# Attention row-maximum pass regrouped by query tile and key tile: scores of four heads per PSUM bank, reduced into a table of partial maxima that is then folded

A Trainium2 kernel in raw Bass, reviewed for correctness before it was run.

## The reference

~~~python
import numpy as np
import jax
import jax.numpy as jnp
def _softmax(x, axis=-1):
    return jax.nn.softmax(x, axis=axis)
def _gelu(x):
    return jax.nn.gelu(x, approximate=True)
def _silu(x):
    return jax.nn.silu(x)
def _sigmoid(x):
    return jax.nn.sigmoid(x)
def _layernorm(x, axis=-1, eps=1e-05):
    m = jnp.mean(x, axis=axis, keepdims=True)
    v = jnp.var(x, axis=axis, keepdims=True)
    return (x - m) / jnp.sqrt(v + eps)
def _scatter_add(tgt, idx, src, axis=0):
    return tgt.at[idx].add(src)
def _segment_sum(src, seg, n):
    return jax.ops.segment_sum(src, seg, n)
kernel_name = 'mk_macaron_d1_jaxref_r8_32f7de'
def setup_inputs(seed: int=0):
    np.random.seed(seed)
    _w = jnp.asarray
    def _L0_attn_setup():
        import jax, jax.numpy as jnp
        import numpy as np
        B, T, C = (2, 256, 128)
        NH = 16
        HD = C // NH
        def build_alibi_bias(n_head, max_len):
            slopes = jnp.arange(1, n_head + 1, dtype=jnp.float32) / n_head
            ar = jnp.arange(max_len, dtype=jnp.float32)
            return slopes[:, None, None] * (ar[None, None, :] - ar[None, :, None])
        key = jax.random.key(seed)
        ks = jax.random.split(key, 7)
        s = 0.02
        return {'x': jax.random.normal(ks[0], (B, T, C), dtype=jnp.float32), 'q_w': jax.random.normal(ks[1], (C, C), dtype=jnp.float32) * s, 'q_b': jnp.zeros((C,), dtype=jnp.float32), 'kv_w': jax.random.normal(ks[2], (C, 2 * C), dtype=jnp.float32) * s, 'kv_b': jnp.zeros((2 * C,), dtype=jnp.float32), 'o_w': jax.random.normal(ks[3], (C, C), dtype=jnp.float32) * s, 'o_b': jnp.zeros((C,), dtype=jnp.float32)}
    _L0_attn_in = _L0_attn_setup()
    def _L0_ffn_setup():
        import jax, jax.numpy as jnp
        import numpy as np
        from jax.scipy.linalg import expm
        B, S, D, E, K, NROT = (2, 256, 128, 8, 2, 3)
        EPS = 1e-05
        def _gelu(x):
            return jax.nn.gelu(x, approximate=False)
        def _forward(x, ln_gamma, ln_beta, abel_w, abel_b, moe_gate_w, moe_gate_b, ew1, eb1, ew2, eb2, gens, gc_w, gc_b):
            residual = x
            mu = jnp.mean(x, axis=-1, keepdims=True)
            var = jnp.mean((x - mu) ** 2, axis=-1, keepdims=True)
            xn = (x - mu) * jax.lax.rsqrt(var + EPS) * ln_gamma + ln_beta
            abel_out = _gelu(xn @ abel_w + abel_b)
            logits = xn @ moe_gate_w + moe_gate_b
            topw, topi = jax.lax.top_k(logits, K)
            topw = jax.nn.softmax(topw, axis=-1)
            w_dense = jnp.sum(jax.nn.one_hot(topi, E, dtype=xn.dtype) * topw[..., None], axis=-2)
            h = _gelu(jnp.einsum('bsd,edh->ebsh', xn, ew1) + eb1[:, None, None, :])
            eo = jnp.einsum('ebsh,ehd->ebsd', h, ew2) + eb2[:, None, None, :]
            moe_out = jnp.einsum('ebsd,bse->bsd', eo, w_dense)
            for i in range(NROT):
                moe_out = moe_out @ expm(gens[i])
            combined = jnp.concatenate([abel_out, moe_out], axis=-1)
            gate = jax.nn.sigmoid(combined @ gc_w + gc_b)
            mixed = abel_out * (1.0 - gate) + moe_out * gate
            return residual + mixed
        key = jax.random.key(seed)
        ks = jax.random.split(key, 16)
        sc = 0.02
        x = jax.random.normal(ks[0], (B, S, D), jnp.float32)
        ln_gamma = 1.0 + sc * jax.random.normal(ks[1], (D,), jnp.float32)
        ln_beta = sc * jax.random.normal(ks[2], (D,), jnp.float32)
        abel_w = sc * jax.random.normal(ks[3], (D, D), jnp.float32)
        abel_b = sc * jax.random.normal(ks[4], (D,), jnp.float32)
        moe_gate_w = sc * jax.random.normal(ks[5], (D, E), jnp.float32)
        moe_gate_b = sc * jax.random.normal(ks[6], (E,), jnp.float32)
        ew1 = sc * jax.random.normal(ks[7], (E, D, 2 * D), jnp.float32)
        eb1 = sc * jax.random.normal(ks[8], (E, 2 * D), jnp.float32)
        ew2 = sc * jax.random.normal(ks[9], (E, 2 * D, D), jnp.float32)
        eb2 = sc * jax.random.normal(ks[10], (E, D), jnp.float32)
        g = sc * jax.random.normal(ks[11], (NROT, D, D), jnp.float32)
        gens = 0.5 * (g - jnp.swapaxes(g, -1, -2))
        gc_w = sc * jax.random.normal(ks[12], (2 * D, 1), jnp.float32)
        gc_b = sc * jax.random.normal(ks[13], (1,), jnp.float32)
        return dict(x=x, ln_gamma=ln_gamma, ln_beta=ln_beta, abel_w=abel_w, abel_b=abel_b, moe_gate_w=moe_gate_w, moe_gate_b=moe_gate_b, ew1=ew1, eb1=eb1, ew2=ew2, eb2=eb2, gens=gens, gc_w=gc_w, gc_b=gc_b)
    _L0_ffn_in = _L0_ffn_setup()
    _d = {'L0_attn_x': _L0_attn_in['x'], 'L0_attn_q_w': _L0_attn_in['q_w'], 'L0_attn_q_b': _L0_attn_in['q_b'], 'L0_attn_kv_w': _L0_attn_in['kv_w'], 'L0_attn_kv_b': _L0_attn_in['kv_b'], 'L0_attn_o_w': _L0_attn_in['o_w'], 'L0_attn_o_b': _L0_attn_in['o_b'], 'L0_ffn_ln_gamma': _L0_ffn_in['ln_gamma'], 'L0_ffn_ln_beta': _L0_ffn_in['ln_beta'], 'L0_ffn_abel_w': _L0_ffn_in['abel_w'], 'L0_ffn_abel_b': _L0_ffn_in['abel_b'], 'L0_ffn_moe_gate_w': _L0_ffn_in['moe_gate_w'], 'L0_ffn_moe_gate_b': _L0_ffn_in['moe_gate_b'], 'L0_ffn_ew1': _L0_ffn_in['ew1'], 'L0_ffn_eb1': _L0_ffn_in['eb1'], 'L0_ffn_ew2': _L0_ffn_in['ew2'], 'L0_ffn_eb2': _L0_ffn_in['eb2'], 'L0_ffn_gens': _L0_ffn_in['gens'], 'L0_ffn_gc_w': _L0_ffn_in['gc_w'], 'L0_ffn_gc_b': _L0_ffn_in['gc_b']}
    _x0 = _d['L0_attn_x']
    _d['L0_attn_x'] = jax.random.normal(jax.random.fold_in(jax.random.key(seed), 1), (8, 512, 128), dtype=_x0.dtype)
    del _x0
    return _d
def reference(L0_attn_x, L0_attn_q_w, L0_attn_q_b, L0_attn_kv_w, L0_attn_kv_b, L0_attn_o_w, L0_attn_o_b, L0_ffn_ln_gamma, L0_ffn_ln_beta, L0_ffn_abel_w, L0_ffn_abel_b, L0_ffn_moe_gate_w, L0_ffn_moe_gate_b, L0_ffn_ew1, L0_ffn_eb1, L0_ffn_ew2, L0_ffn_eb2, L0_ffn_gens, L0_ffn_gc_w, L0_ffn_gc_b):
    def _L0_attn_ref(x, q_w, q_b, kv_w, kv_b, o_w, o_b):
        import jax, jax.numpy as jnp
        import numpy as np
        B, T, C = (2, 256, 128)
        NH = 16
        HD = C // NH
        def build_alibi_bias(n_head, max_len):
            slopes = jnp.arange(1, n_head + 1, dtype=jnp.float32) / n_head
            ar = jnp.arange(max_len, dtype=jnp.float32)
            return slopes[:, None, None] * (ar[None, None, :] - ar[None, :, None])
        Bx, Tx, Cx = x.shape
        q = (x @ q_w + q_b).reshape(Bx, Tx, NH, HD).transpose(0, 2, 1, 3)
        kv = (x @ kv_w + kv_b).reshape(Bx, Tx, 2, NH, HD).transpose(2, 0, 3, 1, 4)
        k, v = (kv[0], kv[1])
        att = jnp.einsum('bhqd,bhkd->bhqk', q, k) * (1.0 / np.sqrt(HD))
        att = att + build_alibi_bias(NH, Tx)[None]
        causal = jnp.tril(jnp.ones((Tx, Tx), dtype=bool))
        att = jnp.where(causal[None, None], att, -jnp.inf)
        att = jax.nn.softmax(att, axis=-1)
        y = jnp.einsum('bhqk,bhkd->bhqd', att, v)
        y = y.transpose(0, 2, 1, 3).reshape(Bx, Tx, Cx)
        return y @ o_w + o_b
    def _L0_ffn_ref(x, ln_gamma, ln_beta, abel_w, abel_b, moe_gate_w, moe_gate_b, ew1, eb1, ew2, eb2, gens, gc_w, gc_b):
        import jax, jax.numpy as jnp
        import numpy as np
        from jax.scipy.linalg import expm
        B, S, D, E, K, NROT = (2, 256, 128, 8, 2, 3)
        EPS = 1e-05
        def _gelu(x):
            return jax.nn.gelu(x, approximate=False)
        def _forward(x, ln_gamma, ln_beta, abel_w, abel_b, moe_gate_w, moe_gate_b, ew1, eb1, ew2, eb2, gens, gc_w, gc_b):
            residual = x
            mu = jnp.mean(x, axis=-1, keepdims=True)
            var = jnp.mean((x - mu) ** 2, axis=-1, keepdims=True)
            xn = (x - mu) * jax.lax.rsqrt(var + EPS) * ln_gamma + ln_beta
            abel_out = _gelu(xn @ abel_w + abel_b)
            logits = xn @ moe_gate_w + moe_gate_b
            topw, topi = jax.lax.top_k(logits, K)
            topw = jax.nn.softmax(topw, axis=-1)
            w_dense = jnp.sum(jax.nn.one_hot(topi, E, dtype=xn.dtype) * topw[..., None], axis=-2)
            h = _gelu(jnp.einsum('bsd,edh->ebsh', xn, ew1) + eb1[:, None, None, :])
            eo = jnp.einsum('ebsh,ehd->ebsd', h, ew2) + eb2[:, None, None, :]
            moe_out = jnp.einsum('ebsd,bse->bsd', eo, w_dense)
            for i in range(NROT):
                moe_out = moe_out @ expm(gens[i])
            combined = jnp.concatenate([abel_out, moe_out], axis=-1)
            gate = jax.nn.sigmoid(combined @ gc_w + gc_b)
            mixed = abel_out * (1.0 - gate) + moe_out * gate
            return residual + mixed
        return _forward(x, ln_gamma, ln_beta, abel_w, abel_b, moe_gate_w, moe_gate_b, ew1, eb1, ew2, eb2, gens, gc_w, gc_b)
    x = L0_attn_x
    x = x + 0.5 * _L0_ffn_ref(_layernorm(x, axis=-1), L0_ffn_ln_gamma, L0_ffn_ln_beta, L0_ffn_abel_w, L0_ffn_abel_b, L0_ffn_moe_gate_w, L0_ffn_moe_gate_b, L0_ffn_ew1, L0_ffn_eb1, L0_ffn_ew2, L0_ffn_eb2, L0_ffn_gens, L0_ffn_gc_w, L0_ffn_gc_b)
    x = x + _L0_attn_ref(_layernorm(x, axis=-1), L0_attn_q_w, L0_attn_q_b, L0_attn_kv_w, L0_attn_kv_b, L0_attn_o_w, L0_attn_o_b)
    x = x + 0.5 * _L0_ffn_ref(_layernorm(x, axis=-1), L0_ffn_ln_gamma, L0_ffn_ln_beta, L0_ffn_abel_w, L0_ffn_abel_b, L0_ffn_moe_gate_w, L0_ffn_moe_gate_b, L0_ffn_ew1, L0_ffn_eb1, L0_ffn_ew2, L0_ffn_eb2, L0_ffn_gens, L0_ffn_gc_w, L0_ffn_gc_b)
    return x
_drawn_inputs = setup_inputs
def setup_inputs(seed=0):
    import zlib
    import numpy as np
    out = dict(_drawn_inputs(seed))
    spreads = {'L0_attn_q_b': (0.0, 0.8), 'L0_attn_kv_b': (0.0, 0.529), 'L0_attn_o_b': (0.0, 0.1)}
    factors = {'L0_attn_q_w': 8.0,
     'L0_attn_kv_w': 3.245,
     'L0_ffn_ln_gamma': 8.0,
     'L0_ffn_ln_beta': 8.0,
     'L0_ffn_abel_b': 8.0,
     'L0_ffn_moe_gate_w': 7.639,
     'L0_ffn_moe_gate_b': 8.0,
     'L0_ffn_ew1': 7.527,
     'L0_ffn_eb1': 8.0,
     'L0_ffn_ew2': 7.393,
     'L0_ffn_eb2': 8.0,
     'L0_ffn_gens': 8.0,
     'L0_ffn_gc_w': 8.0}
    for name, (base, spread) in spreads.items():
        noise = np.random.default_rng([zlib.crc32(name.encode()), seed]).standard_normal(out[name].shape)
        drawn = base * np.exp(spread * noise) if base else spread * noise
        out[name] = jnp.asarray(drawn.astype(out[name].dtype))
    for name, factor in factors.items():
        out[name] = (out[name] * factor).astype(out[name].dtype)
    return out
~~~

## The kernel before

This version passed the check below.

Parts that the change does not touch are left out, as marked.

~~~python
from contextlib import ExitStack
import itertools
import numpy as np
import concourse.bass as bass
from concourse import mybir
FP32 = mybir.dt.float32
FP32R = mybir.dt.float32r
BF16 = mybir.dt.bfloat16
U32 = mybir.dt.uint32
I32 = mybir.dt.int32
ALU = mybir.AluOpType
ACT = mybir.ActivationFunctionType
AX = mybir.AxisListType
P = 128
BATCH, SEQ, D = 8, 512, 128
NT = SEQ // P
CH = BATCH
NH = 16
HD = D // NH
NG = 4
NQ = NH // NG
E = 8
HID = 2 * D
NJ = HID // P
NROT = 3
EPS = 1e-5
SCALE = HD ** -0.5
MASKED = -1e30
SQUARINGS = 18
TAYLOR = 11
SPLIT = (2, 6)
TILES = 2 * CH * NT + 2 * E
QUADS = TILES // NT
PAIRS = TILES // 2
SWITCH = tuple(2 * n + E // NT for n in SPLIT)
RUN_CHUNKS = [n for first in SPLIT for n in (first, CH - first)]
MOST_TILES = 2 * NT * max(RUN_CHUNKS) + E
REGION = CH * SEQ + P
ROW = D + 4
Z_WEIGHT, Z_PLACE = D, D + 1
SPARE = 2 * CH * SEQ
X_BUFS, Y_BUFS, W_BUFS, DEEP = 6, 5, 5, CH
X_TOP = 4
DVE_SUMS = [(1, c) for c in range(CH)]
POOL_SUMS = [(0, c) for c in range(CH)]
EARLY_LOADS = 3
BOUNDED = "counts of comparisons, at most the expert's or row's number, with a clamp at the last expert in the table"
KEY_PIECES = (NH // 2, NH // NG)
def x_slots():
    slots, used = {}, [0] * X_BUFS
    for layer in range(2):
        for q in range(QUADS):
            i = (q + X_TOP * layer) % X_BUFS
            used[i] += 1
            slots[layer, q] = i, used[i]
    return slots
X_SLOTS = x_slots()
FIXED = dict(powers=2 * SQUARINGS, expert_no=NT * E, tile_no=MOST_TILES, steps_of_p=NT * CH, earlier=(E + 1) * E, region=E,
             minus_half=CH * NT, pair_no=2 * CH * NT, three=P // 2, ones=P // 2, before=P // 2, less=2,
             mask_qk=P)
BLOCK = NQ * HD
ROW_MAX = 3 * BLOCK
ROW_BIAS = ROW_MAX + 2 * NQ
ROW_STEP = ROW_BIAS + 3 * NQ
STEP = 32
STEPS = P // STEP - 1
MASK_OPS = 3 * NQ // 2
Q_PARTS = (0, 0, 1)
K_PARTS = (0, 1, 0)
HALF = NG // 2
AT_STATS = 3
AT_OUT, AT_NORMALISE = (5, 7, 9, 11), (6, 8, 10, 12)
AT_Y_T, AT_Y, AT_OUT_PROJECT, AT_NORM, AT_ADD = 13, 14, 15, 14, 17
AT_X_T, AT_X_HIGH, AT_X_LOW = 16, 17, 18
AT_QK_PROJECT, AT_QK, AT_V_PROJECT, AT_V, AT_LOW = 20, 21, 22, 24, 26
AT_VALUES = (2, 4, 5, 7)
AT_MAXIMA, AT_MAX_T, AT_MAX = 34, 36, 36
AT_LAST_VALUES = (1, 1, 2, 3)
AT_LAST_O = 3
AT_G_STATS, AT_G_Z_T, AT_G_XN = 19, 27, 28
AT_G_LOGITS, AT_G_TOP, AT_G_ABEL, AT_G_TANH, AT_G_RANK, AT_G_PLACE = 30, 31, 31, 34, 35, 38
AT_C_TANH = 18
AT_TABLE = 4
UNITS = 10
N_UNITS = UNITS * NG
A_SLOTS, A_FIRST = 34, 3
PT_KB = (0, 640, 1024, 512)
PT_W = 1280
def units():
    for q in range(0, NQ, 2):
        yield "full", q
        yield "mixed", q
        yield "full", q + 1
        yield "mixed", q + 1
        yield "pair", q
def beside(slot):
    def until(n):
        return min(N_UNITS, A_FIRST + (N_UNITS - A_FIRST) * n // A_SLOTS)
    return range(until(slot) if slot else 0, until(slot + 1))
def early(item, last):
    return isinstance(item, int) and item <= last
class Steps:
    def __init__(self, sem, per):
        self.sem, self.per = sem, per
    def value(self, item, step=None):
        return item * self.per + (self.per if step is None else step)
class Run:
    def __init__(self, engine, steps, item):
# ... lines 109 to 119 left out
def macaron_block(nc, x, q_w, q_b, k_w, k_b, v_w, v_b, o_w, o_b, ln_gamma, ln_beta, abel_w, abel_b,
                  moe_gate_w, moe_gate_b, ew1, eb1, ew2, eb2, gens, gc_w, gc_b,
                  ident_c, bias_q_c, bias_k_c, fixed_c, spare_c, out):
    def dram_rows(name, counts):
        return [nc.dram_tensor(f"{name}{run}", (n, ROW), FP32, kind="Internal").ap() for run, n in enumerate(counts)]
    z_rows = dram_rows("z_rows", [(REGION + P) * E] * len(RUN_CHUNKS))
    y_rows = dram_rows("y_rows", [NT * P * SWITCH[0], NT * P * (QUADS - SWITCH[0])] + [SPARE + 2 * E * P] * 2)
    abel_in, abel_act = (nc.dram_tensor(n, (CH * SEQ, D), FP32, kind="Internal").ap() for n in ("abel_in", "abel_act"))
    bias_q_r, bias_k_r = (nc.dram_tensor(n, (p, a, SEQ), FP32R, kind="Internal").ap()
                          for n, p, a in (("bias_q_r", P - ROW_MAX, NG), ("bias_k_r", P, NQ)))
    ctx = ExitStack()
    with ctx:
        def sb(name, shape, dt=FP32):
            return ctx.enter_context(nc.sbuf_tensor(name, shape, dt))
        def bank(name, shape=(P, 512), dt=FP32):
            return ctx.enter_context(nc.psum_tensor(name, list(shape), dt))
        def sem(name):
            return ctx.enter_context(nc.semaphore(name))
        x_all = sb("x_all", [P, CH * NT, D])
        ident = sb("ident", [P, P])
        ident_bf = sb("ident_bf", [P, P], BF16)
        fixed = sb("fixed", [P, sum(FIXED.values())])
        starts = dict(zip(FIXED, itertools.accumulate(FIXED.values(), initial=0)))
        def of_fixed(name, dt=FP32):
            ap = fixed[:, starts[name]:starts[name] + FIXED[name]]
            return ap if dt == FP32 else ap.bitcast(dt)
        consts = of_fixed("powers")
        mask_qk = of_fixed("mask_qk", BF16).rearrange("p (a n) -> p a n", a=2)
        expert_no = of_fixed("expert_no").rearrange("p (t e) -> p t e", t=NT)
        tile_no, steps_of_p, region = of_fixed("tile_no"), of_fixed("steps_of_p"), of_fixed("region")
        earlier = of_fixed("earlier").rearrange("p (a b) -> p a b", b=E)
        halves_of = of_fixed("minus_half").rearrange("p (c t) -> p c t", c=CH)
        pair_no = of_fixed("pair_no", I32).rearrange("p (c k t) -> p c k t", c=CH, k=2)
        three_bf, ones_bf, before_bf = (of_fixed(n, BF16) for n in ("three", "ones", "before"))
        less = of_fixed("less")
        w1 = sb("w1", [P, E, HID])
        w2_rot = sb("w2_rot", [P, E, NJ, ROW])
        expert_bias = sb("expert_bias", [P, E, ROW], BF16)
        hidden_bias = sb("hidden_bias", [P, NJ, E])
        gate_w, gate_bias = sb("gate_w", [P, D + E]), sb("gate_bias", [P, D + E], BF16)
        W_Q, W_K, W_V = (i * D for i in range(3))
# ... lines 161 to 164 left out
        C_GAMMA, C_BETA, C_QB, C_KB, C_GCB, C_QBS, C_GCBH, C_TMP = range(8)
# ... lines 166 to 254 left out
        x_hi, x_lo, qs, ks = parts[:, 0, :], parts[:, 1, :], parts[:, 2:4, :], parts[:, 0:2, :]
        qT = [sb(f"qT{i}", [P, NG, SEQ], FP32R) for i in range(2)]
        with nc.sbuf_tensor("kZ0", [P, NH, SEQ], FP32R) as kZ_0, nc.sbuf_tensor("kZ1", [P, NH, SEQ], FP32R) as kZ_1:
            kZ = [kZ_0, kZ_1]
        beside_kZ = [sb(f"beside_kZ{i}", [P, NH * SEQ]) for i in range(2)]
        ab_all = [beside_kZ[1][:, (CH + c) * SEQ:(CH + c + 1) * SEQ].rearrange("p (t d) -> p t d", t=NT) for c in range(CH)]
        last_sums = [beside_kZ[0][:, c * 2 * NT * ROW:(c + 1) * 2 * NT * ROW].rearrange("p (t k n) -> p t k n", t=NT, k=2)
                     for c in range(CH - 1)] + [sums[:, :, :, :]]
        Z_SIZE = 2 * NT * ROW
        zz_0 = [beside_kZ[0][:, c * Z_SIZE:(c + 1) * Z_SIZE] for c in range(CH - 1)] + [beside_kZ[1][:, 0:Z_SIZE]]
        zz_0 = [z.rearrange("p (k t n) -> p k t n", k=2, t=NT) for z in zz_0]
        def zz(g):
            if g < CH:
                return zz_0[g]
            return zz_1 if g < 2 * CH - 2 else zz_0[g - 2 * CH + 2]
        def terms(layer, c):
            if layer == 0:
                return [(sums, ab_all[0]), (sums_1, ab_all[1])][c] if c < 2 else (sums, ab_next)
            return last_sums[c], ab_all[c]
        vA = [sb(f"vA{i}", [P, NT, NH, HD + 1]) for i in range(2)]
        mx = sb("mx", [P, NT, NQ, NG])
        mx_h = sb("mx_h", [P, NT, NQ, NG], FP32R)
        mx2 = sb("mx2", [P, NT, NQ, 2, NG])
        mT_zero = sb("mT_zero", [32 + 2 * NQ, SEQ], FP32R)
        mT, zeros_max = mT_zero[0:32, :], mT_zero[32:32 + 2 * NQ, :]
        v_next = sb("v_next", [P, SEQ])
        oT = sb("oT", [P, NG, SEQ])
        qs_first, ks_first = oT[:, 0:2, :].bitcast(FP32R), oT[:, 2:4, :].bitcast(FP32R)
        rden = [sb(f"rden{i}", [P, NG, NQ]) for i in range(2)]
        o_flat = oT[:, :, :].rearrange("p a b -> p (a b)")
        gen_sb, gen_T, pow2, rot, pow3_T = (
            o_flat[:, i * NROT * P:(i + 1) * NROT * P].rearrange("p (r n) -> p r n", r=NROT) for i in range(5))
        pair = bank("pair", (P, 2, 512))
        banks = [bank(f"bank{i}") for i in range(6)] + [pair[:, 0, :], pair[:, 1, :]]
        ps_x, ps_up, ps_y = banks[2:4], banks[0:2], banks[4:6]
        DA = D + E
# ... lines 291 to 293 left out
        def ps_rank(g):
            return banks[5] if g < CH else banks[7]
        ps_a, ps_b, ps_o, ps_m = [banks[0], banks[1], banks[4]], banks[2:4], banks[5], banks[6:8]
        NA = len(ps_a)
        ps_b_last = ps_b + ps_a[:2]
# ... lines 299 to 303 left out
        LOADS_W, LOADS_GATE = 11, 6
        ld_pool = sem("ld_pool")
        cst, att_cst = sem("cst"), sem("att_cst")
        ZEROED = 5
# ... lines 308 to 372 left out
        att_roots_ok = Steps(sem("att_roots_ok"), 1)
        x_transposed = Steps(sem("x_transposed"), 1)
        x_high_ok = Steps(sem("x_high_ok"), 1)
        x_low_ok = Steps(sem("x_low_ok"), 1)
        q_projected, k_projected, v_projected = Steps(sem("q_projected"), 1), Steps(sem("k_projected"), 1), Steps(sem("v_projected"), 1)
        q_out, k_out, q_high_ok, k_high_ok = (Steps(sem(n), 1) for n in ("q_out", "k_out", "q_high_ok", "k_high_ok"))
        v_next_ok = Steps(sem("v_next_ok"), 1)
        qk_split = Steps(sem("qk_split"), 2)
        v_placed = Steps(sem("v_placed"), 1)
        operands_in = [Steps(sem(f"operands_in{h}"), 16 * (3 + 3 * NQ + 1)) for h in range(2)]
        a_scores = Steps(sem("a_scores"), N_UNITS)
        reduced = Steps(sem("reduced"), N_UNITS)
        max_split = Steps(sem("max_split"), 3)
        max_transposed = Steps(sem("max_transposed"), 1)
        max_rows = Steps(sem("max_rows"), 1)
        max_in = Steps(sem("max_in"), 16)
        b_scores = Steps(sem("b_scores"), N_UNITS)
        exp_ok = Steps(sem("exp_ok"), N_UNITS)
        triangle_ok = Steps(sem("triangle_ok"), NG * MASK_OPS)
        passed_pool = sem("passed_pool")
        values_ok = Steps(sem("values_ok"), NG)
        o_out = Steps(sem("o_out"), NG)
        o_transposed = Steps(sem("o_transposed"), NT)
        y_normalised = Steps(sem("y_normalised"), 2 * NT)
        y_transposed = Steps(sem("y_transposed"), 1)
# ... lines 398 to 401 left out
        block = ctx.enter_context(nc.Block())
        def wait(engine, steps, item, step=None):
            engine.wait_ge(steps.sem, steps.value(item, step))
        def over_batches(engine, body):
            for b in range(BATCH):
                body(b, b % 2, b == 0, min(2, BATCH - 1 - b))
        def z_sent_up_to(engine, g):
            engine.wait_ge(z_sent[g % DEEP], 16 * 2 * NT * (g // DEEP + 1))
        def z_done(engine, g, step=None):
            if CH <= g < 2 * CH - 1:
                wait(engine, z_made, g - CH, None if step is None else (1 if step == 1 else 2))
            else:
                wait(engine, z_ok, min(g, CH), step)
# ... lines 415 to 419 left out
        def y_sent_up_to(engine, layer, q):
# ... lines 421 to 423 left out
            else:
                engine.wait_ge(y_sent[n % Y_BUFS], 16 * NT * len(range(n, QUADS - 1, -Y_BUFS)))
        def x_buffer(layer, q):
            return xg[X_SLOTS[layer, q][0]]
# ... lines 428 to 442 left out
        def operands(engine, b, u, h):
# ... lines 444 to 446 left out
            else:
                wait(engine, b_scores, b - 2, UNITS * HALF * (h + 1))
            wait(engine, qk_split, b)
            groups = slice(HALF * h, HALF * (h + 1))
            engine.dma_start(qT[u][ROW_MAX:ROW_MAX + 2 * NQ, groups, :].bitcast(FP32),
                         zeros_max.bitcast(FP32).unsqueeze(1)
                         .to_broadcast([2 * NQ, HALF, SEQ])).then_inc(operands_in[h].sem, 16)
            q_src, k_src = (qs_first, ks_first) if early(b, 0) else (qs, ks)
            rows_h = P // 2 * h
            for r in range(3):
                engine.dma_start(qT[u][BLOCK * r:BLOCK * (r + 1), groups, :].bitcast(FP32),
                             q_src[rows_h:rows_h + P // 2, Q_PARTS[r], :].bitcast(FP32)).then_inc(operands_in[h].sem, 16)
                for q in range(NQ):
                    row, src = BLOCK * r + HD * q, rows_h + HD * HALF * q
                    engine.dma_start(kZ[u][row:row + HD, NG * q + HALF * h:NG * q + HALF * (h + 1), :].bitcast(FP32),
                                 k_src[src:src + HD * HALF, K_PARTS[r], :].bitcast(FP32)).then_inc(operands_in[h].sem, 16)
        def abel_terms_gone(engine):
            wait(engine, abel_added, 0)
            engine.wait_ge(ab_stored, 16 * CH)
            x_done(engine, 0, 1)
        def key_rows(engine, u, first, n):
            q = first // NG
            engine.dma_start(kZ[u][:, first:first + n, :].bitcast(FP32),
                             bias_k_r[:, q:q + 1, :].bitcast(FP32).to_broadcast([P, n, SEQ])).then_inc(bias_in[u], 16)
        def up_to(engine, steps, layer, n):
            engine.wait_ge(steps.sem, steps.per * layer + n)
        def xs(b, t=None):
            return x_all[:, NT * b:NT * b + NT, :] if t is None else x_all[:, NT * b + t, :]
        def over_tiles(row, width):
            return rows[:, row:row + width].unsqueeze(1).to_broadcast([P, NT, width])
        @block.sync
        def _(sp):
# ... lines 479 to 484 left out
            for dst, src in ((small_w[:, W_Q:W_Q + D], q_w), (small_w[:, W_K:W_K + D], k_w), (small_w[:, W_V:W_V + D], v_w),
                             (w2_in, ew2.rearrange("e (j p) d -> p e j d", p=P))):
                sp.dma_start(dst, src).then_inc(ld_w, 16)
            sp.dma_start(wo_sb[:, :], o_w).then_inc(w1_in, 16)
            w1_rows = ew1.rearrange("e p h -> p e h")
# ... lines 490 to 594 left out
            load_abel_act(2)
            wait(sp, a_scores, 0, 1)
            operands(sp, 1, 1, 0)
            for run in range(2, 4):
# ... lines 599 to 640 left out
        def _(pool):
# ... lines 642 to 683 left out
            def send_z(g, picks=(0, 1), tiles=range(NT)):
# ... lines 685 to 687 left out
                for k in picks:
                    for t in tiles:
                        g_.indirect_dma_start(z_rows[run], bass.IndirectOffsetOnAxis(place[g % DEEP][:, k, t:t + 1], 0),
                                              zz(g)[:, k, t, :], None).then_inc(z_sent[g % DEEP], 16)
            def gather(c, picks=(0, 1), tiles=range(NT)):
                run = run_of_chunk(0, c)
# ... lines 694 to 747 left out
            def experts():
                def send_y(p):
# ... lines 750 to 752 left out
                    for i in range(2):
                        t = 2 * (p % 2) + i
                        up_to(pool, y_weighted, 1, 2 * p + i + 1)
                        g_.indirect_dma_start(y_rows[run], bass.IndirectOffsetOnAxis(x_[:, t, Z_PLACE:Z_PLACE + 1].bitcast(I32), 0),
                                              y_[:, t, :], None).then_inc(y_sent[(QUADS + q) % Y_BUFS], 16)
                for p in range(PAIRS):
                    beside_experts(p)
# ... lines 760 to 763 left out
            def v_place(b, u):
# ... lines 765 to 769 left out
                g_.tensor_tensor(vA[u][:, :, :, 0:HD],
                                 v_next[:, :].rearrange("p (t h d) -> p t h d", t=NT, h=NH),
                                 rows[:, R_VB:R_VB + D].rearrange("p (h d) -> p h d", h=NH).unsqueeze(1)
                                 .to_broadcast([P, NT, NH, HD]), ALU.add).then_inc(v_placed.sem, 1)
            def triangle(b, t, q):
                wait(pool, exp_ok, b, UNITS * t + 5 * (q // 2 + 1))
                pool.sem_inc(passed_pool, 1)
                two = pT[t % 2][:, q:q + 2, :]
# ... lines 778 to 833 left out
        def _(act):
# ... lines 835 to 869 left out
            def q_high(b):
                wait(act, q_out, b)
                dst = qs_first if early(b, 0) else qs
                a_(dst[:, 0, :], qf, ACT.Copy).then_inc(q_high_ok.sem, 1)
            act.dma_start(fixed[:, :], fixed_c).then_inc(ld_fixed, 16)
            act.dma_start(gen_sb, gens.rearrange("r p n -> p r n")).then_inc(ld_gen, 16)
            for dst, vec in ((C_GAMMA, ln_gamma), (C_BETA, ln_beta)):
# ... lines 877 to 925 left out
            def abel_bias(g):
# ... lines 927 to 934 left out
                into = ab_all[CH - 1].rearrange("p t d -> p (t d)") if g == 2 * CH - 1 else ab_in
                a_(into.rearrange("p (b t d) -> p b t d", b=2, t=2), ps_al[:, :, :, 0:D], ACT.Copy).then_inc(abel_biased.sem, 1)
            def tanh_gap(g):
                wait(act, routed, g, 10)
# ... lines 939 to 948 left out
            def load_bias(n):
                if n == 0:
                    act.wait_ge(bias_cast, 32)
                if n < 2:
                    act.dma_start(qT[n][ROW_MAX:P, :, :].bitcast(FP32), bias_q_r.bitcast(FP32)).then_inc(bias_in[n], 16)
                    return
                if n == 2:
# ... lines 956 to 1057 left out
            def exp_(b, n):
# ... lines 1059 to 1071 left out
                else:
                    dst = pT[t % 2][:, q:q + 2, 1024:PT_W]
                    src = score_bank(b, n)[0][:, :].rearrange("p (h n) -> p h n", h=2)
                a_(dst, src, ACT.Exp).then_inc(exp_ok.sem, 1)
            def maxima(b):
                wait(act, max_transposed, b)
# ... lines 1078 to 1138 left out
        def _(dve):
            v = nc.vector
            s = Run(dve, set_dve, 0)
            def hand(semaphore):
                s.join()
                dve.sem_inc(semaphore, 1)
            def statistics(run, src, mv_, var_):
                for t in range(NT):
                    run.step(v.bn_stats(stat[:, t, :], src(t)))
# ... lines 1148 to 1152 left out
            def first_statistics(i):
# ... lines 1154 to 1163 left out
                run.end()
            def three_parts(src, left, parts_):
                s.step(v.tensor_copy(parts_[0], src))
                s.join()
# ... lines 1168 to 1182 left out
                s.join()
                s.step(v.tensor_copy(gate_bias[0:3, :], ag_left[0:3, :]))
                hand(gate_bias_ok)
            def small_parts():
                dve.wait_ge(hi_ok, 1)
                s.step(v.tensor_tensor(small_lo[:, :], small_w, small_hi[:, :], ALU.subtract))
                hand(lo_ok)
            def norms():
                dve.wait_ge(ld_gen, 16)
                v.tensor_reduce(norm, gen_sb, AX.X, ALU.add, apply_absolute_value=True).then_inc(norm_ok, 1)
                s.step(v.tensor_copy(ident_bf[:, :], ident[:, :]))
                s.step(v.memset(jump[:, 0:1], 0.0))
                s.step(v.memset(rot_x[:, D:ROW], 0.0))
                s.step(v.tensor_copy(filled[:, :], region))
            def largest_norms():
                dve.wait_ge(norm_rows, 1)
                dve.wait_ge(cst, ZEROED)
                s.step(v.tensor_reduce(norm_all[0:NROT, 0:1], banks[0][0:NROT, 0:P], AX.X, ALU.max))
                s.join()
                s.step(v.tensor_scalar(norm_row[0:NROT, :], ident[0:NROT, 0:1].to_broadcast([NROT, P]), 0.0, norm_all[0:NROT, 0:1],
                                       ALU.mult, ALU.add))
                hand(norm_spread)
                dve.wait_ge(norm_max, 1)
                s.step(v.tensor_copy(norm_all, banks[1][:, 0:NROT]))
                s.join()
            def scale_generators():
                for r in range(NROT):
                    s.step(v.tensor_scalar(over[:, r, :], consts[:, 0:SQUARINGS], norm_all[:, r:r + 1], None,
                                           ALU.is_lt))
                s.join()
                s.step(v.tensor_tensor(shrink[:, :, :], over[:, :, :],
                                       consts[:, SQUARINGS:2 * SQUARINGS].unsqueeze(1)
                                       .to_broadcast([P, NROT, SQUARINGS]), ALU.mult))
                s.join()
                s.step(v.tensor_scalar(shrink[:, :, :], shrink[:, :, :], 1.0, None, ALU.add))
# ... lines 1218 to 1271 left out
            def fold_rotation():
# ... lines 1273 to 1291 left out
                hand(w_ready)
            def normalise_tiles(run, src, mean, rs, dst):
                for t in range(NT):
                    run.step(v.tensor_scalar(dst(t), src(t), mean[:, t, 0:1], rs[:, t:t + 1],
# ... lines 1296 to 1462 left out
            def experts(layer):
                def y_out_(p):
# ... lines 1465 to 1468 left out
                    for i in range(2):
                        t = 2 * (p % 2) + i
                        v.tensor_scalar(y_buffer(layer, q)[:, t, :], ps_y[p % 2][:, ROW * i:ROW * (i + 1)],
                                        x_buffer(layer, q)[:, t, Z_WEIGHT:Z_WEIGHT + 1], None, ALU.mult).then_inc(y_weighted.sem, 1)
                def abel_dots(c):
                    if c:
# ... lines 1475 to 1567 left out
                keep_squares(range(3 * n - 6, 3 * n - 5))
                gate_place(n)
                if n + 2 < CH:
                    gate_shift(n + 2)
                keep_squares(range(3 * n - 5, 3 * n - 3))
                if n == 2:
                    small_parts()
                if n == 3:
                    make_table(0)
            fold_rotation()
            def reduce_(b, n):
                t, i = divmod(n, UNITS)
                kind, q = list(units())[i]
                wait(dve, a_scores, b, n + 1)
                if n == 0 and not early(b, 0):
                    wait(dve, max_split, b - 1)
                src = ps_a[n % NA]
                if kind == "full":
                    v.tensor_reduce(mx[:, 3, q, t:t + 1], src[:, :], AX.X, ALU.max).then_inc(reduced.sem, 1)
                elif kind == "mixed":
                    v.tensor_reduce(mx[:, 2, q, t:t + 1], src[:, 0:384], AX.X, ALU.max)
                    v.tensor_reduce(mx[:, 0, q, t:t + 1], src[:, 384:512], AX.X, ALU.max).then_inc(reduced.sem, 1)
                else:
                    v.tensor_reduce(mx[:, 1, q:q + 2, t], src[:, :].rearrange("p (h n) -> p h n", h=2),
                                    AX.X, ALU.max).then_inc(reduced.sem, 1)
            def maxima(b):
                run = Run(dve, max_split, b)
                wait(dve, reduced, b)
                run.step(v.tensor_scalar(mx_h[:, :, :, :], mx[:, :, :, :], -1.0, None, ALU.mult))
                run.join()
                if not early(b, 0):
                    wait(dve, max_transposed, b - 1)
                mh = mx_h[:, :, :, :].bitcast(FP32)
                run.step(v.tensor_copy(mx2[:, :, :, 0, :], mh))
                run.step(v.scalar_tensor_tensor(mx2[:, :, :, 1, :], mx[:, :, :, :], -1.0, mh,
                                                ALU.mult, ALU.subtract))
                run.end()
            def normalise(b, i):
                run = Run(dve, y_normalised, b)
                run.done = 2 * i
                wait(dve, o_transposed, b, i + 1)
                src = ps_m[i % 2][:, :].rearrange("p (t q c) -> p t q c", t=NG, q=NQ)
                if i == 0 and not early(b, 0):
                    wait(dve, y_transposed, b - 1)
                run.step(v.reciprocal(rden[i % 2][:, :, :], src[:, :, :, HD]))
                run.join()
                run.step(v.tensor_tensor(yn[:, i, :].rearrange("p (q t c) -> p t q c", t=NG, q=NQ),
                                         src[:, :, :, 0:HD],
                                         rden[i % 2][:, :, :].unsqueeze(3).to_broadcast([P, NG, NQ, HD]), ALU.mult))
            def add_out(b):
                wait(dve, o_projected, b)
# ... lines 1619 to 1709 left out
        def _(pe):
            mm = nc.tensor.matmul
            def split_product(outp, a_hi, a_lo, b_hi, b_lo):
                mm(outp, a_hi, b_hi, start=True, stop=False)
                mm(outp, a_hi, b_lo, start=False, stop=False)
                return mm(outp, a_lo, b_hi, start=False, stop=True)
            def each(bank_, lhsT, rhs):
                for r in range(NROT):
                    last = mm(banks[bank_][:, r * P:(r + 1) * P], lhsT[:, r, :], rhs[:, r, :], start=True, stop=True)
                last.then_inc(series_pe, 1)
            def each_transposed(bank_, src):
                for r in range(NROT):
                    last = nc.tensor.transpose(banks[bank_][:, r * P:(r + 1) * P], src[:, r, :], ident[:, :])
# ... lines 1723 to 1765 left out
            def fold_rotation():
                pe.wait_ge(squared, 1 + NROT * SQUARINGS)
                pe.wait_ge(w2T_ok, 5)
                mm(banks[3][:, 0:P], exp_T[:, 1, :], exp_m[:, 2, :], start=True, stop=True).then_inc(rot_pe, 1)
                pe.wait_ge(rot_ok, 1)
                mm(banks[3][:, P:2 * P], exp_T[:, 0, :], rot[:, 0, :], start=True, stop=True).then_inc(rot_pe, 1)
                pe.wait_ge(rot_ok, 2)
                mm(banks[3][:, 2 * P:2 * P + ROW], b2_T, rot_x, start=True, stop=True).then_inc(rot_pe, 1)
                wait(pe, xn_ok, CH - 1)
                wait(pe, placed, CH - 1, 5)
                for q in range(6):
# ... lines 1777 to 1781 left out
                    last.then_inc(rot_pe, 1)
            def tile(ap, t):
                return ap[:, t * P:(t + 1) * P]
            def transpose_x(b):
# ... lines 1786 to 1862 left out
            def experts(layer):
# ... lines 1864 to 1876 left out
                def up(p):
# ... lines 1878 to 1887 left out
                    elif layer:
                        wait(pe, exp_ok, BATCH - 1)
                        wait(pe, reduced, BATCH - 1)
                    up_to(pe, w1_copied, layer, 2 * p + 2)
                    for i in range(2):
# ... lines 1893 to 1898 left out
                def down(p):
# ... lines 1900 to 1903 left out
                    elif layer:
                        wait(pe, reduced, BATCH - 1)
                        wait(pe, o_out, BATCH - 1)
                    for i in range(2):
# ... lines 1908 to 1949 left out
                    transpose_z(n + 1)
                square(range(3 * n - 6, 3 * n - 5))
                ranks(n)
                square(range(3 * n - 5, 3 * n - 4))
                if n + 1 < CH:
                    abel_logits(n + 1)
                square(range(3 * n - 4, 3 * n - 3))
                if n - 2 < E // 2:
                    transpose_w2(n - 2)
                if n == 6:
                    transpose_b2()
            fold_rotation()
            def masks(bank_, kind, mask, cols_):
                if kind == "full":
                    return mm(bank_[:, cols_[0]:cols_[0] + P], ident_bf[:, :], mask[:, 0, :],
                              start=False, stop=True)
                if kind == "mixed":
                    return mm(bank_[:, cols_[1]:cols_[1] + 2 * P], ident_bf[:, :],
                              mask[:, :, :].rearrange("p a n -> p (a n)"), start=False, stop=True,
                              skip_group_check=True)
                return mm(bank_[:, :].rearrange("p (a n) -> p a n", a=2)[:, :, cols_[2]:cols_[2] + P],
                          ident_bf[:, :], mask[:, :, :], start=False, stop=True, skip_group_check=True)
            def scores_for_max(b, u, n):
                t, i = divmod(n, UNITS)
                kind, q = list(units())[i]
                bank_ = ps_a[n % NA]
                if n % (N_UNITS // 2) == 0:
                    wait(pe, operands_in[n // (N_UNITS // 2)], b)
                if n >= NA:
                    wait(pe, reduced, b, n - NA + 1)
                elif not early(b, 0):
                    wait(pe, reduced, b - 1)
                else:
                    wait(pe, hidden_ok, 0)
                    wait(pe, y_weighted, 0)
                head = NG * q + t
                def rows_keys(outp, query_tile, h, keys, start):
                    mm(outp, qT[u][:, t, query_tile * P:(query_tile + 1) * P], kZ[u][:, h, 0:keys],
                       start=start, stop=False, skip_group_check=(kind != "full"))
                if kind == "full":
                    rows_keys(bank_[:, :], 3, head, 4 * P, True)
                elif kind == "mixed":
                    rows_keys(bank_[:, 0:3 * P], 2, head, 3 * P, True)
                    rows_keys(bank_[:, 3 * P:4 * P], 0, head, P, False)
                else:
                    rows_keys(bank_[:, 0:2 * P], 1, head, 2 * P, True)
                    rows_keys(bank_[:, 2 * P:4 * P], 1, head + NG, 2 * P, False)
                masks(bank_, kind, mask_qk, (3 * P, 2 * P, P)).then_inc(a_scores.sem, 1)
            def transpose_max(b):
                wait(pe, max_split, b)
                if b >= 2:
                    wait(pe, routed, CH + b - 2, 1)
                    wait(pe, abel_biased, CH + b - 2)
                else:
                    wait(pe, k_out, b + 1)
                for i in range(NT):
                    last = nc.tensor.transpose(ps_m[0][0:32, i * P:(i + 1) * P],
                                               mx2[:, i, :, :, :].rearrange("p g a t -> p (g a t)"), ident[:, :])
                last.then_inc(max_transposed.sem, 1)
            def scores(b, u, n):
                t, i = divmod(n, UNITS)
                kind, q = list(units())[i]
                bank_, ring = score_bank(b, n)
                if n == 0:
                    wait(pe, max_in, b)
                if early(b, 0) and n < ring:
                    wait(pe, x_out, 0)
                elif ring == 2:
                    pe.wait_ge(exp_ok.sem, exp_ok.value(b, n - 1))
                elif n < 2:
                    wait(pe, exp_ok, b - 1)
                elif n < ring:
                    wait(pe, reduced, b)
                else:
                    wait(pe, exp_ok, b, n - ring + 1)
                head = NG * q + t
                def keys_rows(outp, block_, h, start):
                    lo = block_ * P
                    return mm(outp, kZ[u][:, h, lo:lo + P], qT[u][:, t, lo:SEQ], start=start, stop=True,
# ... lines 2029 to 2038 left out
            def values(b, u, t, kb):
                pe.wait_ge(exp_ok.sem, exp_ok.value(b, UNITS * (t + 1)))
                pe.wait_ge(triangle_ok.sem, triangle_ok.value(b, MASK_OPS * t + 4 + (0, 1, 2, 1)[kb]))
                if kb == 0:
# ... lines 2043 to 2148 left out
_FFN = ["ln_gamma", "ln_beta", "abel_w", "abel_b", "moe_gate_w", "moe_gate_b", "ew1", "eb1", "ew2", "eb2",
# ... lines 2150 to 2162 left out
def constants():
# ... lines 2164 to 2167 left out
    for q in range(NQ):
# ... lines 2169 to 2176 left out
        bias_k[ROW_MAX + 2 * q:ROW_MAX + 2 * (q + 1), q] = 1.0
    spare = np.zeros((2 * E * P, ROW), f)
    spare[:, Z_PLACE] = (SPARE + np.arange(2 * E * P)).astype(np.int32).view(f)
    for kb in range(NT):
        for j in range(STEPS):
            row = ROW_STEP + STEPS * kb + j
            bias_q[row] = np.where((i // P == kb) & (i % P < STEP * (j + 1)), f(MASKED), f(0.0))
            bias_k[row] = (i // P == kb) & (i % P >= STEP * (j + 1))
    fixed = {"powers": np.concatenate([2.0 ** np.arange(SQUARINGS), 2.0 ** -(np.arange(SQUARINGS) + 1.0) - 1.0]),
             "expert_no": np.tile(np.arange(E), NT), "tile_no": np.arange(MOST_TILES), "steps_of_p": P * np.arange(NT * CH),
             "earlier": (np.arange(E + 1)[:, None] > np.arange(E)).reshape(-1), "region": REGION * np.arange(E),
             "minus_half": np.full(CH * NT, -0.5)}
    fixed = {n: np.tile(a.astype(f), (P, 1)) for n, a in fixed.items()}
    p, c, k, t = np.meshgrid(np.arange(P), np.arange(CH), np.arange(2), np.arange(NT), indexing="ij")
    fixed["pair_no"] = (2 * (SEQ * c + P * t + p) + k).reshape(P, -1).astype(np.int32).view(f)
    def as_bf16(a):
        return (np.ascontiguousarray(a, f).view(np.uint32) >> 16).astype(np.uint16).view(f)
    p = np.arange(P)
    fixed["three"] = as_bf16(np.tile(p[:, None] < 3, (1, P)))
    fixed["ones"] = as_bf16(np.ones((P, P)))
    fixed["before"] = as_bf16(p[:, None] < p)
    fixed["less"] = np.stack([-(p >= 1).astype(f), -(p >= 2).astype(f)], axis=1)
    fixed["mask_qk"] = as_bf16(np.tile(np.where(p[:, None] >= p, 0.0, MASKED), (1, 2)))
    fixed = np.concatenate([fixed[n] for n in FIXED], axis=1)
    return {"ident": np.eye(P, dtype=f), "bias_q": bias_q, "bias_k": bias_k, "fixed": fixed, "spare": spare}
def kernel(**inputs):
    import concourse.bacc as bacc
    from concourse.bass_utils import run_bass_kernel_spmd
    nc = bacc.Bacc("TRN2", target_bir_lowering=False, num_devices=1)
    arrays, args = {}, []
    for name, a in arguments(inputs).items():
        a = np.ascontiguousarray(a)
        arrays[f"in_{name}"] = a
        args.append(nc.dram_tensor(f"in_{name}", a.shape, mybir.dt.from_np(a.dtype), kind="ExternalInput").ap())
    out = nc.dram_tensor("out", (BATCH, SEQ, D), FP32, kind="ExternalOutput").ap()
# ... lines 2212 to 2215 left out
~~~

## The change

The pass that finds each row's largest score now works on ten causal (query tile, key tile) pairs per head group instead of units of three shapes. One matmul computes a pair for four heads and fills exactly one bank. Only the four diagonal pairs need a second, mask matmul, and one reduction per unit writes four partial maxima. A small table, preset to a very low value where no key tile applies, is folded over key tiles before the existing high/low split, and the mask constant shrinks to one copy.

~~~diff
--- before.py
+++ after.py
@@ -25,8 +25,9 @@
 NROT = 3
 EPS = 1e-5
 SCALE = HD ** -0.5
 MASKED = -1e30
+LEAST = -3e38
 SQUARINGS = 18
 TAYLOR = 11
 SPLIT = (2, 6)
 TILES = 2 * CH * NT + 2 * E
@@ -56,9 +57,9 @@
     return slots
 X_SLOTS = x_slots()
 FIXED = dict(powers=2 * SQUARINGS, expert_no=NT * E, tile_no=MOST_TILES, steps_of_p=NT * CH, earlier=(E + 1) * E, region=E,
              minus_half=CH * NT, pair_no=2 * CH * NT, three=P // 2, ones=P // 2, before=P // 2, less=2,
-             mask_qk=P)
+             mask_qk=P // 2)
 BLOCK = NQ * HD
 ROW_MAX = 3 * BLOCK
 ROW_BIAS = ROW_MAX + 2 * NQ
 ROW_STEP = ROW_BIAS + 3 * NQ
@@ -92,8 +93,10 @@
         yield "mixed", q
         yield "full", q + 1
         yield "mixed", q + 1
         yield "pair", q
+MAX_UNITS = ((3, 0), (0, 0), (3, 1), (1, 1), (3, 2), (1, 0), (2, 2), (2, 0), (3, 3), (2, 1))
+assert len(MAX_UNITS) == UNITS
 def beside(slot):
     def until(n):
         return min(N_UNITS, A_FIRST + (N_UNITS - A_FIRST) * n // A_SLOTS)
     return range(until(slot) if slot else 0, until(slot + 1))
@@ -143,9 +146,9 @@
         def of_fixed(name, dt=FP32):
             ap = fixed[:, starts[name]:starts[name] + FIXED[name]]
             return ap if dt == FP32 else ap.bitcast(dt)
         consts = of_fixed("powers")
-        mask_qk = of_fixed("mask_qk", BF16).rearrange("p (a n) -> p a n", a=2)
+        mask_qk = of_fixed("mask_qk", BF16)
         expert_no = of_fixed("expert_no").rearrange("p (t e) -> p t e", t=NT)
         tile_no, steps_of_p, region = of_fixed("tile_no"), of_fixed("steps_of_p"), of_fixed("region")
         earlier = of_fixed("earlier").rearrange("p (a b) -> p a b", b=E)
         halves_of = of_fixed("minus_half").rearrange("p (c t) -> p c t", c=CH)
@@ -272,8 +275,9 @@
                 return [(sums, ab_all[0]), (sums_1, ab_all[1])][c] if c < 2 else (sums, ab_next)
             return last_sums[c], ab_all[c]
         vA = [sb(f"vA{i}", [P, NT, NH, HD + 1]) for i in range(2)]
         mx = sb("mx", [P, NT, NQ, NG])
+        mx_of = sb("mx_of", [P, NT, NQ, NG, NT])
         mx_h = sb("mx_h", [P, NT, NQ, NG], FP32R)
         mx2 = sb("mx2", [P, NT, NQ, 2, NG])
         mT_zero = sb("mT_zero", [32 + 2 * NQ, SEQ], FP32R)
         mT, zeros_max = mT_zero[0:32, :], mT_zero[32:32 + 2 * NQ, :]
@@ -381,9 +385,9 @@
         v_placed = Steps(sem("v_placed"), 1)
         operands_in = [Steps(sem(f"operands_in{h}"), 16 * (3 + 3 * NQ + 1)) for h in range(2)]
         a_scores = Steps(sem("a_scores"), N_UNITS)
         reduced = Steps(sem("reduced"), N_UNITS)
-        max_split = Steps(sem("max_split"), 3)
+        max_split = Steps(sem("max_split"), 4)
         max_transposed = Steps(sem("max_transposed"), 1)
         max_rows = Steps(sem("max_rows"), 1)
         max_in = Steps(sem("max_in"), 16)
         b_scores = Steps(sem("b_scores"), N_UNITS)
@@ -1191,8 +1195,9 @@
                 dve.wait_ge(ld_gen, 16)
                 v.tensor_reduce(norm, gen_sb, AX.X, ALU.add, apply_absolute_value=True).then_inc(norm_ok, 1)
                 s.step(v.tensor_copy(ident_bf[:, :], ident[:, :]))
                 s.step(v.memset(jump[:, 0:1], 0.0))
+                s.step(v.memset(mx_of[:, :, :, :, :], LEAST))
                 s.step(v.memset(rot_x[:, D:ROW], 0.0))
                 s.step(v.tensor_copy(filled[:, :], region))
             def largest_norms():
                 dve.wait_ge(norm_rows, 1)
@@ -1576,24 +1581,20 @@
                     make_table(0)
             fold_rotation()
             def reduce_(b, n):
                 t, i = divmod(n, UNITS)
-                kind, q = list(units())[i]
+                queries, keys = MAX_UNITS[i]
                 wait(dve, a_scores, b, n + 1)
                 if n == 0 and not early(b, 0):
                     wait(dve, max_split, b - 1)
-                src = ps_a[n % NA]
-                if kind == "full":
-                    v.tensor_reduce(mx[:, 3, q, t:t + 1], src[:, :], AX.X, ALU.max).then_inc(reduced.sem, 1)
-                elif kind == "mixed":
-                    v.tensor_reduce(mx[:, 2, q, t:t + 1], src[:, 0:384], AX.X, ALU.max)
-                    v.tensor_reduce(mx[:, 0, q, t:t + 1], src[:, 384:512], AX.X, ALU.max).then_inc(reduced.sem, 1)
-                else:
-                    v.tensor_reduce(mx[:, 1, q:q + 2, t], src[:, :].rearrange("p (h n) -> p h n", h=2),
-                                    AX.X, ALU.max).then_inc(reduced.sem, 1)
+                v.tensor_reduce(mx_of[:, queries, :, t, keys], ps_a[n % NA][:, :].rearrange("p (q n) -> p q n", q=NQ),
+                                AX.X, ALU.max).then_inc(reduced.sem, 1)
             def maxima(b):
                 run = Run(dve, max_split, b)
                 wait(dve, reduced, b)
+                run.step(v.tensor_reduce(mx[:, :, :, :].rearrange("p g q t -> p (g q t)"),
+                                         mx_of[:, :, :, :, :].rearrange("p g q t k -> p (g q t) k"), AX.X, ALU.max))
+                run.join()
                 run.step(v.tensor_scalar(mx_h[:, :, :, :], mx[:, :, :, :], -1.0, None, ALU.mult))
                 run.join()
                 if not early(b, 0):
                     wait(dve, max_transposed, b - 1)
@@ -1958,22 +1959,12 @@
                     transpose_w2(n - 2)
                 if n == 6:
                     transpose_b2()
             fold_rotation()
-            def masks(bank_, kind, mask, cols_):
-                if kind == "full":
-                    return mm(bank_[:, cols_[0]:cols_[0] + P], ident_bf[:, :], mask[:, 0, :],
-                              start=False, stop=True)
-                if kind == "mixed":
-                    return mm(bank_[:, cols_[1]:cols_[1] + 2 * P], ident_bf[:, :],
-                              mask[:, :, :].rearrange("p a n -> p (a n)"), start=False, stop=True,
-                              skip_group_check=True)
-                return mm(bank_[:, :].rearrange("p (a n) -> p a n", a=2)[:, :, cols_[2]:cols_[2] + P],
-                          ident_bf[:, :], mask[:, :, :], start=False, stop=True, skip_group_check=True)
             def scores_for_max(b, u, n):
                 t, i = divmod(n, UNITS)
-                kind, q = list(units())[i]
-                bank_ = ps_a[n % NA]
+                queries, keys = MAX_UNITS[i]
+                into = ps_a[n % NA][:, :].rearrange("p (q n) -> p q n", q=NQ)
                 if n % (N_UNITS // 2) == 0:
                     wait(pe, operands_in[n // (N_UNITS // 2)], b)
                 if n >= NA:
                     wait(pe, reduced, b, n - NA + 1)
@@ -1981,21 +1972,14 @@
                     wait(pe, reduced, b - 1)
                 else:
                     wait(pe, hidden_ok, 0)
                     wait(pe, y_weighted, 0)
-                head = NG * q + t
-                def rows_keys(outp, query_tile, h, keys, start):
-                    mm(outp, qT[u][:, t, query_tile * P:(query_tile + 1) * P], kZ[u][:, h, 0:keys],
-                       start=start, stop=False, skip_group_check=(kind != "full"))
-                if kind == "full":
-                    rows_keys(bank_[:, :], 3, head, 4 * P, True)
-                elif kind == "mixed":
-                    rows_keys(bank_[:, 0:3 * P], 2, head, 3 * P, True)
-                    rows_keys(bank_[:, 3 * P:4 * P], 0, head, P, False)
-                else:
-                    rows_keys(bank_[:, 0:2 * P], 1, head, 2 * P, True)
-                    rows_keys(bank_[:, 2 * P:4 * P], 1, head + NG, 2 * P, False)
-                masks(bank_, kind, mask_qk, (3 * P, 2 * P, P)).then_inc(a_scores.sem, 1)
+                heads = kZ[u][:, :, P * keys:P * (keys + 1)].rearrange("p (q t) n -> p q t n", t=NG)[:, :, t, :]
+                last = mm(into, qT[u][:, t, P * queries:P * (queries + 1)], heads, start=True, stop=(queries != keys))
+                if queries == keys:
+                    last = mm(into, ident_bf[:, :], mask_qk[:, :].unsqueeze(1).to_broadcast([P, NQ, P]),
+                              start=False, stop=True)
+                last.then_inc(a_scores.sem, 1)
             def transpose_max(b):
                 wait(pe, max_split, b)
                 if b >= 2:
                     wait(pe, routed, CH + b - 2, 1)
@@ -2195,9 +2179,9 @@
     fixed["three"] = as_bf16(np.tile(p[:, None] < 3, (1, P)))
     fixed["ones"] = as_bf16(np.ones((P, P)))
     fixed["before"] = as_bf16(p[:, None] < p)
     fixed["less"] = np.stack([-(p >= 1).astype(f), -(p >= 2).astype(f)], axis=1)
-    fixed["mask_qk"] = as_bf16(np.tile(np.where(p[:, None] >= p, 0.0, MASKED), (1, 2)))
+    fixed["mask_qk"] = as_bf16(np.where(p[:, None] >= p, 0.0, MASKED))
     fixed = np.concatenate([fixed[n] for n in FIXED], axis=1)
     return {"ident": np.eye(P, dtype=f), "bias_q": bias_q, "bias_k": bias_k, "fixed": fixed, "spare": spare}
 def kernel(**inputs):
     import concourse.bacc as bacc
~~~

## The check

The check is the build for the chip, then a run in the instruction-level simulator with its race detector on. The run must end, and the outputs must be finite and agree with the reference within bounds. The ways it can end:

A. it passes
B. a data race: two accesses to the same memory (SBUF, PSUM or DRAM) that nothing orders, a PSUM bank conflict among them
C. a semaphore race: a wait that different increments can meet, or an increment or clear that is not ordered with a wait and can change what the wait sees
D. deadlock or hang: instructions wait on each other for ever, whether the build finds the cycle, the simulator stops, or the run times out
E. NaN or inf turns up in an output or on the way
F. wrong values: finite, but they differ from the reference by more than the check allows
G. a read of memory that was never written or still holds another tile's data, or an access out of bounds
H. the build refuses the kernel: no space, an operand or instruction that the hardware rules do not allow, or a check of the builder such as low-precision accumulation
I. the chip stops the program with an error

## The review, before the run

**Coverage of the units.** `MAX_UNITS` holds (0,0), (1,0), (1,1), (2,0), (2,1), (2,2), (3,0), (3,1), (3,2) and (3,3). That is the whole lower triangle, each pair once, and the assert pins ten. `N_UNITS` stays 40. Each unit still increments `a_scores` once, on `last`, and `reduced` once.

**Operands.** `heads` splits the 16 heads as `"p (q t) n -> p q t n"` and takes `t`. This gives heads `NG*q + t`, the same heads the old `head = NG * q + t` visited. The moving operand is [128, 4, 128], or 512 columns, and the output is one 2 KiB bank. The partitions are queries, and `mask_qk` is 0 where `p[:, None] >= p`, so the identity product puts the mask in the right orientation. The bf16 mask is 128 columns in 64 fp32 words, which matches `mask_qk=P // 2`, and it is the last entry of `FIXED`.

**PSUM groups.** An off-diagonal unit is one matmul with `start=True` and `stop=True`. A diagonal unit opens and then closes over the same 512 columns with nothing between. Every column read has been written. Bank reuse is unchanged: `wait(pe, reduced, b, n - NA + 1)` frees unit `n-3` before unit `n` overwrites its bank.

**Halves of kZ.** Units with `t` in {0, 1} run after `operands_in[0]` and read only the heads that half loads, for every `q`. Loads for half 1 may still be writing heads with `t` in {2, 3}. The new read is strided, so its bounding interval covers those heads, but its bytes do not. A detector that compared intervals would complain here. The kernel already keeps indirect scatters to disjoint rows of one DRAM tensor in flight, which suggests finer tracking.

**`mx_of`.**
- The memset is an `s.step`, and the `s.join()` in `largest_norms` orders it before later DVE work.
- `reduce_` writes [P, 4] at `[:, queries, :, t, keys]`. The fold reads it after `wait(dve, reduced, b)`.
- The next batch's first write waits for `max_split` of `b - 1`, which also covers the reuse of `mx` and `mx_h`.
- Entries above the diagonal are never written again and stay at -3e38, which is finite in fp32 and loses every comparison. The dimension order g, q, t, k agrees with the flattened `mx`.

**Counts.** `maxima` now makes four steps: the fold, the negation, the copy and the residual. `max_split` became 4, and the visible waits use full items. The setup run has one more step. Its joins follow its own count and its handovers go through separate semaphores, so no visible literal shifts. A literal wait on `set_dve` in an omitted part would be harmed, but nothing shown suggests one.

**Instruction forms.** The memset has four free dimensions, which fits the 4-D tensor layout that the Trainium skill's SBUF page describes. The reductions take [P, 4, 128] to [P, 4] and [P, 64, 4] to [P, 64]. The mask's moving operand has a zero step over `q`. That is an ordinary access pattern, though no visible matmul used one before.

**Numerics.** The old maximum ran over keys up to the diagonal tile with the same mask added. Taking the maximum per key tile and then over tiles gives the same value. The step rows contribute an exact zero off the diagonal. On it they add further multiples of -1e30, which stay finite.

**Removed code.** `masks` had a visible use only in this pass. `keys_rows` in the second pass closes its own groups with `stop=True`, and `units()` is kept for it.

**Space.** `mx_of` costs 4·4·4·4·4 = 1024 bytes per partition and the smaller mask returns 256, so the net is 768 more. The visible tensors already take about 142 KiB, and the omitted ones include large buffers. The allocation is clearly packed, and the free margin cannot be computed from what is shown. This is the place that deserves the least trust.

Chances: A 0.79, B 0.05, C 0.01, D 0.02, E 0.01, F 0.03, G 0.01, H 0.07, I 0.01.

Forecast: A

## The result

The version passed the check. It also gave the right result on a Trainium2 chip.

## Which parts matter

Each of these was run through the same check:

- the change without its part at lines 1962 to 2199 (from `def masks(bank_, kind, mask, cols_):`) of the kernel before: was refused by the build ("AssertionError: in_.size() = 83712, out.size() = 75520 in_.shape = (128, 654), out.shape = (128, 590) /   line 2213, in kernel: macaron_block(nc, *args, out) /   line 837, in macaron_block: @block.scalar")

## Why

The run with a part left out bears on one place. Without lines 1962 to 2199, `constants()` still tiles the mask twice while `FIXED` says `mask_qk=P // 2`. The refusal gives widths 654 and 590. The new entries of `FIXED` add up to 590, and the difference of 64 fp32 words is one 128-column bf16 mask. So the width in `FIXED` and the array in `constants()` must change together. The build stopped there, so that run says nothing about the matmul half of the same part. The rest is read from the code, with the pass of the whole version behind it.

**Coverage.** `MAX_UNITS` lists each (query tile, key tile) pair on or below the diagonal once, ten in all. `N_UNITS` stays 40, and each unit gives one `a_scores` and one `reduced` increment. A shorter list would fail the assert, but a pair replaced by a repeat of another would pass it, leave its entry at `LEAST` and could lower some row maxima, with no count to show it (not run).

**Keys of four heads at once.** The old pass reached one or two heads per unit. The new one reads heads `t`, `NG + t`, `2*NG + t` and `3*NG + t` from the first unit of each `t`. `wait(pe, operands_in[n // (N_UNITS // 2)], b)` covers this, because one half loads `NG*q + HALF*h` to `NG*q + HALF*(h+1)` for every `q`. Its full count is 16·(3 + 3·NQ + 1), which is 3 query DMAs, 12 key DMAs and one of zeros. The strided read spans heads of the other half that may still be arriving, but it touches none of their bytes, and the race detector raised nothing. Had the halves been cut by `q` instead of `t`, this wait would have been too weak (not run).

**Banks.** `into` is 4·128 = 512 fp32 columns, one whole bank. A diagonal unit is `start=True, stop=False`, then the mask with `start=False, stop=True` over the same columns. An off-diagonal unit closes at once through `stop=(queries != keys)`. `wait(pe, reduced, b, n - NA + 1)` means units 0 to n-3 have been reduced, and unit n-3 is the last user of that bank. The new single reduction reads the whole bank and carries the increment.

**The table of partial maxima.** A unit writes `mx_of[:, queries, :, t, keys]`, so entries with `keys > queries` are never written by a reduction. `v.memset(mx_of[:, :, :, :, :], LEAST)` fills them once. Without it the fold would read bytes never written (not run). -3e38 is finite in fp32 and below every masked score. Every row has its own diagonal key, so a real score wins. The fold starts after `wait(dve, reduced, b)`, and the next batch's first reduction waits for `max_split` of `b - 1`.

**Counts.** `maxima` now makes four steps, and `max_split` is `Steps(sem("max_split"), 4)`. With 3 left there, the per-item count would no longer match the four steps (not run; `Run` is not printed in full). The `run.join()` after the fold is there to order `mx` before the negation reads it; its body is not printed.

**Values and space.** A maximum per key tile followed by a maximum over tiles is the maximum over the row. The extra step-row terms on the diagonal fall only on keys that the mask already removes. The build accepted 1024 more bytes per partition for `mx_of`, less 256 from the mask. How much room is left is not settled.

## On a chip

The version also gave the right result on a Trainium2 chip. Dependent Vector instructions matter there: the Trainium skill's page "VectorE: DVE Perf Modes" reports stale same-engine reads on trn2 where two consecutive Vector instructions, writer and reader, have no semaphore between them. The printed code puts `wait(dve, reduced, b)` before the fold and `run.join()` after it; no chip run without them is shown.

## The review in hindsight

The forecast was right. What decided it was following `heads` back to `operands` and finding that each half loads its heads for every `q`, together with the statement that above-diagonal entries of `mx_of` come only from the memset. The review also matched the mask's width to `FIXED`, the place that the part-out run shows must agree with `constants()`.

Two small flaws remain. The sum "about 142 KiB" for the visible tensors is too high: the printed allocations come to about 137 KiB, counting `kZ` once and `mx_of` in. The review also did not spell out that the first unit now needs key heads which the old order reached only later, although its check of the halves covers that case.

## What to carry to other kernels

When a packed constant shrinks, change its declared width and the array that fills it together, and add up the columns on both sides. When a loop is regrouped to read several heads or tiles at once, check that the waits in front of each trip cover everything that trip now reads, the first trip included. When partial results go into a table, ask which entries no trip writes and what fills them. When a step is added to a counted sequence, check the per-item count behind every wait on it.
